# Adaptive layer-norm causal attention block with rotary embedding and output projection

A Trainium2 kernel in raw Bass, and a series of changes to it. Each change is traced through the code, then its result is given.

The kernel runs a causal attention block over batches and over groups of four heads, on hand-written instruction queues for the sync, Pool, Scalar, Vector and PE engines. For each group, four chunks of 512 positions go through the QKV products in PSUM, a rotary turn in `xr` and `xw`, a split into two fp16 halves in `half`, and transfers that stack the halves into `qk`. While the 40 attention steps of group G run, the score maxima of group G + 1 are formed in three ring banks, following a plan that `unit_plan` computes at build time. Output projections, normalisations of finished batches and the head of the next batch are threaded into the same steps. Counting semaphores such as `x_evac`, `turned`, `hi_done`, `lo_done`, `ring_full` and `ring_free` order the queues against each other.

## The inputs

The reference program's inputs, by name, type and shape:

~~~text
L0_attn_x: float32 [4, 2048, 512]
L0_attn_W_qkv: float32 [512, 1536]
L0_attn_b_qkv: float32 [1536]
L0_attn_W_proj: float32 [512, 512]
L0_attn_b_proj: float32 [512]
L0_ffn_attn_mask: bool [2048, 2048]
L0_ffn_Wg: float32 [512, 16]
L0_ffn_Wq: float32 [16, 512, 64]
L0_ffn_bq: float32 [16, 64]
L0_ffn_Wkv: float32 [16, 512, 128]
L0_ffn_bkv: float32 [16, 128]
L0_ffn_Wo: float32 [16, 64, 512]
L0_ffn_bo: float32 [512]
L0_ffn_ln_g: float32 [512]
L0_ffn_ln_b: float32 [512]
L0_c: float32 [4, 512]
L0_wmod: float32 [512, 3072]
~~~

## The kernel

This version passes the check below. Parts that the changes do not touch are left out, as marked.

~~~python
from contextlib import ExitStack
import concourse.bass as bass
from concourse import mybir
ALU = mybir.AluOpType
ACT = mybir.ActivationFunctionType
AX = mybir.AxisListType
F32 = mybir.dt.float32
F16 = mybir.dt.float16
BF16 = mybir.dt.bfloat16
P = 128
EPS = 1e-5
W_SCALE = 64.0
M_SCALE = 256.0
MASKED = -1e30
def wait_value(count):
    return max(count, 0) if isinstance(count, int) else count
def adaln_block_kernel(nc, x, w_qkv, b_qkv, w_proj, b_proj, ln_g, ln_b, c, w_mod, b_cols, rope, out):
    B, T, C = x.shape
    N_QKV = w_qkv.shape[1]
    HS = 32
    H = C // HS
    HG = P // HS
    NG = H // HG
    KC = C // P
    NT = T // P
    QC = 512
    TPC = QC // P
    NC_ = T // QC
    GW = HG * 3 * HS
    R = 3 * HS
    RM = R + 2
    SCALE = float(HS) ** -0.5
    STEPS = [(cq, kt) for cq in range(NC_) for kt in range(TPC * (cq + 1))]
    UNITS = [(qt, kc) for qt in range(NT) for kc in range(qt // TPC + 1)]
    NS = len(STEPS)
    assert len(UNITS) == NS
    PAIRS = [s for s, (cq, kt) in enumerate(STEPS) if kt < TPC * cq and kt % 2 == 0]
    NP = len(PAIRS)
    LEAVE = {cq: max(i for i, (q, _) in enumerate(STEPS) if q == cq) + 1 for cq in range(NC_ - 1)}
    LEAVE[NC_ - 1] = -1
    FAST = {"leave": 0, 0: 1, 1: 1, 2: 2, 3: 2, "norm": 2, "high": 3, "low": 4, "store": 5}
    LATE = {0: 2, 1: 2, 2: 3, 3: 3, "norm": 3, "high": 4, "low": 4, "store": 5}
    SLOW = {"leave": 0, 0: 1, 1: 2, 2: 3, 3: 4, "norm": 4, "high": 5, "low": 6, "store": 7}
    def leaving(s, stage, own):
        for cq, at in LEAVE.items():
            steps = LATE if cq == NC_ - 1 else FAST if own else SLOW
            if stage in steps and at + steps[stage] == s:
                return cq
        return None
    T0 = (NT - NT // 3 - 1) // 2
    HEAD_AT = {6 + 2 * k: k for k in range(NT)}
    OWN_AT = {start + 2 * k: TPC * cq + k for cq, start in enumerate((12, 20, 31)) for k in range(TPC)}
    def tail_at(g, first, last):
        if first:
            return {}
        if g < 2:
            return {s: g * T0 + k for k, s in enumerate((2, 8, 16, 24, 30))}
        if g == (2 if last else 3):
            return {s: 2 * T0 + k for k, s in enumerate((2, 8, 14, 20, 26, 30))}
        return {}
    def head_at(g, last):
        return HEAD_AT if g == 2 and not last else {}
    def own_at(g, last):
        return OWN_AT if g == NG - 1 and last else {}
    def product_load(s, tail, head):
        def width(s):
            cq, kt = STEPS[s]
            return (TPC - max(kt - TPC * cq, 0)) / TPC
        load = 4 * width(s)
        if s > 0:
            load += 4.2 * width(s - 1)
            if STEPS[s - 1][1] >= TPC * STEPS[s - 1][0]:
                load += 4.2 * width(s - 1)
        return load + 4.2 * (s - 3 in PAIRS) + 6 * (s in tail) + 2 * (s in head)
    def vector_load(s, tail, head):
        load = 2.4 * sum(leaving(s, part, False) is not None for part in range(TPC))
        load += sum(c * (s - at in tail) for at, c in ((0, 1.7), (2, 2.2), (4, 4), (6, 2.2), (8, 4)))
        return load + 2.7 * (s in head) + 2.2 * (s + 2 in head) + (s + 1 in head)
    def unit_plan(tail, head):
        fits = lambda r: [min(5, max(0, r * product_load(s, tail, head) - vector_load(s, tail, head))) for s in range(NS)]
        r = 0.0
        while sum(fits(r)) < NS * HG:
            r += 0.01
        plan, k, done = [], 0, 0.0
        for room in fits(r):
            done += room
            upto = min(NS * HG, k + 5, int(done + 0.5))
            plan.append([(i // HG, i % HG) for i in range(k, upto)])
            k = upto
        assert k == NS * HG
        return plan
    RING = NG * NS * HG + 2 * NT
    ot_d = nc.dram_tensor("attn_out_T", (B, P, NG, 2, T), F16, kind="Internal").ap()
    mod_d = nc.dram_tensor("modulation", (B, 8, C), F32, kind="Internal").ap()
    w16_d = nc.dram_tensor("w_qkv_halves", (P, 2, KC, N_QKV), F16, kind="Internal").ap()
    with ExitStack() as ctx:
        def sb(name, shape, dt):
            return ctx.enter_context(nc.sbuf_tensor(name, shape, dt))
        def sem(name):
            return ctx.enter_context(nc.semaphore(name))
        hT = sb("hT", [P, 2, KC, T], F16)
# ... lines 102 to 104 left out
        v32 = sb("v32", [P, 2, NT, HG * HS], F32)
        prob = sb("prob", [P, 3, 2, 2, QC], F32)
        psum2 = sb("psum2", [P, 2, 2, QC], F32)
        bc = sb("bc", [P, 6, C], F32)
        bv = sb("bv", [P, HG * HS], F32)
        bqk = sb("bqk", [P, NG * 2], F32)
        turn = sb("turn", [P, 2, 2, QC], F32)
        xs = sb("xs", [P, 2, C], F32)
        wk = sb("wk", [P, 2, C], F32)
# ... lines 114 to 159 left out
        NBK = 3
        ps_scores = [ctx.enter_context(nc.psum_tensor(f"ps_scores{i}", [P, QC], F32)) for i in range(NBK)]
        ps_out = ctx.enter_context(nc.psum_tensor("ps_out", [P, QC], F32))
        ps_den = ctx.enter_context(nc.psum_tensor("ps_den", [P, QC], F32))
        ring = [ctx.enter_context(nc.psum_tensor(f"ring{i}", [P, QC], F32)) for i in range(NBK)]
        mod_banks = ps_scores + [ps_out, ps_den, ring[2]]
        c_ld, w_ld, wm_ld, row_ld, rope_ld = (sem(n) for n in ("c_ld", "w_ld", "wm_ld", "row_ld", "rope_ld"))
        w_hi, wqkv_split, wproj_split, w_st = (sem(n) for n in ("w_hi", "wqkv_split", "wproj_split", "w_st"))
        consts, silu_e, silu_done, mod_mm, mod_row, mod_st, scale_rows = (
            sem(n) for n in ("consts", "silu_e", "silu_done", "mod_mm", "mod_row", "mod_st", "scale_rows"))
        turn_done, turn_free = sem("turn_done"), sem("turn_free")
        col_ld, bc_ld, ot_dma = (sem(n) for n in ("col_ld", "bc_ld", "ot_dma"))
        x_ld, ot_ld, out_dma = ([sem(f"{n}{i}") for i in range(2)] for n in ("x_ld", "ot_ld", "out_dma"))
        wg_ld = sem("wg_ld")
        head_stat, head_rstd, head_norm, head_scaled, head_hi, head_done = (
            sem(n) for n in ("head_stat", "head_rstd", "head_norm", "head_scaled", "head_hi", "head_done"))
        qk_mm, v_mm, x_evac, v_evac, sin_done, turned, hi_done, lo_done = (
            sem(n) for n in ("qk_mm", "v_mm", "x_evac", "v_evac", "sin_done", "turned", "hi_done", "lo_done"))
        turn_ld = [sem(f"turn_ld{i}") for i in range(2)]
        stack_dma = [sem(f"stack_dma{i}") for i in range(2)]
        ring_full, ring_free = sem("ring_full"), sem("ring_free")
        max_split, max_turned, max_rows, max_dma = (
            sem(n) for n in ("max_split", "max_turned", "max_rows", "max_dma"))
        scores_done, exp_done, prob_used, pair_sum, pair_used = (
            sem(n) for n in ("scores_done", "exp_done", "prob_used", "pair_sum", "pair_used"))
        sums_left, recip_done, out_normed, out_hi, out_split, end_split = (
            sem(n) for n in ("sums_left", "recip_done", "out_normed", "out_hi", "out_split", "end_split"))
        tail_x_bias, tail_x1_sum, tail_stats1, tail_rstd1, tail_x1_shift, tail_stats2, tail_rstd2, tail_done = (
            sem(n) for n in ("tail_x_bias", "tail_x1_sum", "tail_stats1", "tail_rstd1", "tail_x1_shift",
                             "tail_stats2", "tail_rstd2", "tail_done"))
        def job_base(b):
            return NT // 2 if isinstance(b, int) and b == 0 else NT * b
# ... lines 192 to 196 left out
        assert NC_ == 4 and NBK == 3
        def job(G, c, kind):
            return 2 * (NC_ * G + c) + kind
        def batches(body):
# ... lines 201 to 205 left out
        def _(sp):
            def load_x(b, t, to=None):
                if not isinstance(b, int):
                    sp.wait_ge(mod_st, 32)
                sp.dma_start(xs[:, t % 2, :] if to is None else to, x[b, t * P:(t + 1) * P, :]).then_inc(x_ld[t % 2], 16)
            def load_columns(b):
                with nc.allow_non_contiguous_dma(reason="a batch's columns of the modulation, 1024 words"):
# ... lines 213 to 227 left out
            for i, row in enumerate((b_proj, ln_g, ln_b)):
                sp.dma_start(prow[:, i, :], row.rearrange("(a n) -> a n", a=1).to_broadcast([B, C])).then_inc(row_ld, 16)
            sp.dma_start(bqk[:], b_cols).then_inc(rope_ld, 16)
            sp.wait_ge(wqkv_split, 1)
            sp.dma_start(w16_d, stage_w16).then_inc(w_st, 16)
# ... lines 233 to 244 left out
            sp.wait_ge(mod_st, 32)
            def load_turn(S):
                if S >= 2:
                    sp.wait_ge(turned, 2 * (S - 1))
                c = S % NC_
                sp.dma_start(turn[:, S % 2], rope[:, :, c * QC:(c + 1) * QC]).then_inc(turn_ld[S % 2], 16)
            def stack_halves(G, c, kind):
                j = job(G, c, kind)
                sp.wait_ge(lo_done, j + 1)
                for r, a in enumerate((0, 0, 1) if kind == 0 else (0, 1, 0)):
                    sp.dma_start(qk[r * HS:(r + 1) * HS, G % 2, kind, :, c * QC:(c + 1) * QC],
                                 half[:, kind, a, :]).then_inc(stack_dma[kind], 16)
            def qkv(G, before):
                for c in range(NC_):
                    if c > 0:
                        stack_halves(G, c - 1, 1)
                    if G < NG * B - 1 or c < NC_ - 1:
                        load_turn(NC_ * G + c + 1)
                    if c == 0 and before is not None:
                        maxima_rows(before, before % 2)
                    stack_halves(G, c, 0)
                stack_halves(G, NC_ - 1, 1)
            def maxima_rows(G, par):
                sp.wait_ge(max_rows, G + 1)
                for i in range(2):
                    sp.dma_start(qk[R + i:R + i + 1, par, 0, :, :].rearrange("p h (t q) -> p (h t) q", q=P),
                                 mrow[i * HG * NT:(i + 1) * HG * NT, :]).then_inc(max_dma, 16)
            def tail_loads(b, t, xs_use, count):
                Z = NT * b + t
# ... lines 274 to 296 left out
            def body(b, first, last):
                for g in range(NG):
                    if last and g == NG - 1:
                        maxima_rows(NG * b + g, g % 2)
                    else:
                        qkv(NG * b + g + 1, NG * b + g)
                    if not (last and g >= NG - 2):
                        sp.wait_ge(v_evac, NC_ * (NG * b + g + 2))
                        load_group((g + 2) % NG)
                    tail, head, own = tail_at(g, first, last), head_at(g, last), own_at(g, last)
                    for s in range(NS):
                        cq = leaving(s, "store", bool(own))
                        if cq == NC_ - 1 and g == 0 and not first:
                            store_ot(b - 1, NG - 1, cq)
                        elif cq is not None and not (cq == NC_ - 1 and g == 0):
                            store_ot(b, g - (cq == NC_ - 1), cq)
                        if s + 2 in tail:
                            t = tail[s + 2]
                            Z = NT * (b - 1) + t
                            if t < 2 or (t < 2 * T0 + 2 and t >= 2 * T0 and not last):
                                tail_loads(b - 1, t, head_norm, NT * (b + 1 + (t > 1)))
                            else:
                                tail_loads(b - 1, t, tail_done, Z - 1)
                        if s - 9 in tail:
                            store_out(b - 1, tail[s - 9])
                        if s + 2 in own:
                            tail_loads(b, own[s + 2], tail_done, NT * b + own[s + 2] - 1)
                        if s - 2 in own:
                            store_out(b, own[s - 2])
                        if own and s == NS - 2:
                            sp.wait_ge(pair_used, NP * (NG * B - 1))
                            sp.wait_ge(tail_x_bias, NT * B - TPC)
                            for t in range(NT - TPC, NT):
                                load_x(B - 1, t, end_x[:, t - (NT - TPC), :])
                            end_attention(NT - TPC)
                        if s == 0 and head:
                            load_columns(b + 1)
                        if s + 5 in head:
                            t = head[s + 5]
                            if t >= 2 or first:
                                sp.wait_ge(head_norm, NT * (b + 1) + t - 1)
                            elif t == 0:
                                sp.wait_ge(tail_done, NT * (b - 1) + 2 * T0)
                            load_x(b + 1, t)
            def store_ot(b, g, cq):
                sp.wait_ge(out_split, NC_ * (NG * b + g) + cq + 1)
                sp.wait_ge(mod_st, 32)
                sp.dma_start(ot_d[b, :, g, :, cq * QC:(cq + 1) * QC], ot16[:]).then_inc(ot_dma, 16)
            load_turn(0)
            qkv(0, None)
# ... lines 347 to 354 left out
        def _(pool):
# ... lines 356 to 372 left out
            def inv_std(dst, src):
                pool.tensor_tensor(vare[:, 0, :], src[:, 1:2], eps_t[:], ALU.add)
                pool.drain()
                return pool.tensor_tensor(dst, vare[:, 0, :], neg_half[:], ALU.pow)
            def head_tile(b, t):
                pool.wait_ge(head_stat, NT * b + t + 1)
                inv_std(rstd[:, t % 2, :], mv[:, t % 2, :]).then_inc(head_rstd, 1)
            def sines(G, c, kind):
                j = job(G, c, kind)
                S = NC_ * G + c
                pool.wait_ge(turn_ld[S % 2], 16 * (S // 2 + 1))
                pool.wait_ge(x_evac, j + 1)
                pool.tensor_tensor(xw[:, j % 2, :], xw[:, j % 2, :], turn[:, S % 2, 1, :], ALU.mult).then_inc(sin_done, 1)
            def head_low(b, t):
                pool.wait_ge(head_hi, NT * b + t + 1)
                pool.tensor_tensor(hT[:, 1, :, t * P:(t + 1) * P], x1[:, t % 2, :].rearrange("p (k q) -> p k q", k=KC),
                                   hT[:, 0, :, t * P:(t + 1) * P], ALU.subtract).then_inc(head_done, 1)
            def add_pair(G, j):
                s = PAIRS[j]
                for p in range(2):
                    pool.wait_ge(exp_done, HG * (NS * G + s + 1) + 2 * p + 2)
                    pool.wait_ge(pair_used, wait_value(NP * G + j))
                    pool.tensor_tensor(psum2[:, p], prob[:, s % 3, p], prob[:, (s + 1) % 3, p],
                                       ALU.add).then_inc(pair_sum, 1)
            def out_norm(G, cq):
                pool.wait_ge(recip_done, TPC * (NC_ * G + cq + 1))
                pool.tensor_tensor(osum[:], osum[:], dsum[:], ALU.mult).then_inc(out_normed, 1)
            def out_low(G, cq):
                pool.wait_ge(out_hi, NC_ * G + cq + 1)
                pool.tensor_tensor(ot16[:, 1, :], osum[:], ot16[:, 0, :],
                                   ALU.subtract).then_inc(out_split, 1)
            def tail_x(b, t, job):
                if t == 0:
                    pool.wait_ge(bc_ld, 16 * (b + 1))
                x_, _, _ = tail_buffers(b, t)
                pool.wait_ge(x_ld[t % 2], 16 * (job + 1))
                pool.tensor_tensor(x_, x_, bc[:, 1, :], ALU.add).then_inc(tail_x_bias, 1)
            def tail_stage(b, t, stage, use, job):
                Z = NT * b + t
                i = t % 2
                if stage == 0:
                    tail_x(b, t, job)
                    pool.drain()
                    pool.wait_ge(ring_free, use + 1)
                    pool.wait_ge(out_dma[i], 16 * (NT // 2 * b + t // 2))
                    pool.tensor_tensor(x1[:, i, :], wk[:, i, :], xs[:, i, :], ALU.add).then_inc(tail_x1_sum, 1)
                elif stage == 1:
                    tail_inverse1(b, t)
                elif stage == 3:
                    tail_inverse2(b, t)
                pool.drain()
            def tail_inverse1(b, t):
                pool.wait_ge(tail_stats1, NT * b + t + 1)
                inv_std(rstd[:, t % 2, :], mv[:, t % 2, :]).then_inc(tail_rstd1, 1)
                x_, _, x1_ = tail_buffers(b, t)
                pool.tensor_tensor(x_, x1_, bc[:, 5, :], ALU.add).then_inc(tail_x1_shift, 1)
            def tail_inverse2(b, t):
                pool.drain()
                pool.wait_ge(tail_stats2, NT * b + t + 1)
                inv_std(rstd2[:, t % 2, :], mv2[:, t % 2, :]).then_inc(tail_rstd2, 1)
            for t in range(NT + 1):
                if t < NT:
                    pool.drain()
                    head_tile(0, t)
                if t >= 1:
                    head_low(0, t - 1)
            for c in range(NC_):
                for kind in range(2):
                    sines(0, c, kind)
            for par in range(2):
                pool.drain()
                pool.memset(qk[R:RM, par, 1, :, :], M_SCALE)
            pool.drain().then_inc(scale_rows, 1)
            def body(b, first, last):
                jobs = job_base(b)
                n = 0
                bank0 = ring_first(b)
                for g in range(NG):
                    G = NG * b + g
                    nxt = not (last and g == NG - 1)
                    if nxt:
                        for c in range(NC_):
                            for kind in range(2):
                                sines(G + 1, c, kind)
                    pool.drain()
                    tail, head, own = tail_at(g, first, last), head_at(g, last), own_at(g, last)
                    plan = unit_plan(tail, head)
                    uses = {}
                    for s in range(NS):
                        if nxt:
                            n += len(plan[s])
                        if s in tail:
                            uses[tail[s]] = ring_base(b) + n
                        n += (s in tail) + (s in head) + (s in own)
                        if s - 1 in PAIRS and nxt:
                            add_pair(G, PAIRS.index(s - 1))
                        for stage in (0, 1, 3):
                            if s - 2 * stage in tail:
                                t = tail[s - 2 * stage]
                                job = jobs + t // 2 + (NT // 2 if t >= 2 * T0 and not last else 0)
                                tail_stage(b - 1, t, stage, uses[t], job)
                        if s in own:
                            tail_x(b, own[s], jobs + NT // 2 + own[s] // 2)
                        if s - 1 in own:
                            tail_inverse1(b, own[s - 1])
                        if s - 2 in own:
                            tail_inverse2(b, own[s - 2])
                            pool.drain()
                        if s + 2 in head:
                            head_tile(b + 1, head[s + 2])
                            pool.drain()
                        if s - 1 in head:
                            head_low(b + 1, head[s - 1])
                        for stage, out_stage in (("norm", out_norm), ("low", out_low)):
                            cq = leaving(s, stage, bool(own))
                            if cq is not None and not (cq == NC_ - 1 and g == 0 and first):
                                out_stage(G - (cq == NC_ - 1), cq)
# ... lines 490 to 499 left out
        def _(act):
            act.wait_ge(c_ld, 16 * KC)
            act.activation(eT[:], cT[:], ACT.Exp, scale=-1.0).then_inc(silu_e, 1)
            act.wait_ge(w_ld, 32)
            act.activation(stage_w16[:, 0], stage_wqkv, ACT.Copy, scale=W_SCALE).then_inc(w_hi, 1)
            act.activation(wp16[:, 0], stage_wproj, ACT.Copy, scale=W_SCALE).then_inc(w_hi, 1)
            act.wait_ge(col_ld, 32)
            act.wait_ge(wproj_split, 1)
            for t in range(NT):
# ... lines 509 to 511 left out
                for k in range(KC):
                    scaled = act.activation(x1[:, t % 2, k * P:(k + 1) * P], ring[t % NBK][:, k * P:(k + 1) * P],
                                            ACT.Identity, bias=colmod[:, 0, k:k + 1], scale=colmod[:, 1, k:k + 1])
                scaled.then_inc(turn_free, 1)
                act.drain()
                act.copy(hT[:, 0, :, t * P:(t + 1) * P],
                         x1[:, t % 2, :].rearrange("p (k q) -> p k q", k=KC)).then_inc(head_hi, 1)
            def leave_qk(G, g, c, kind):
                j = job(G, c, kind)
                act.wait_ge(qk_mm, j + 1)
                act.wait_ge(lo_done, wait_value(j - 1))
                bias = bqk[:, 2 * g + kind:2 * g + kind + 1]
                for lo in (0, P // 2):
                    hi = P // 2 - lo
                    act.activation(xw[lo:lo + P // 2, j % 2, :], ps_scores[kind][hi:hi + P // 2, :], ACT.Identity,
                                   bias=bias[hi:hi + P // 2, :], scale=1.0 / W_SCALE)
                act.activation(xr[:, j % 2, :], ps_scores[kind][:, :], ACT.Identity, bias=bias,
                               scale=1.0 / W_SCALE).then_inc(x_evac, 1)
            def high(G, c, kind):
                j = job(G, c, kind)
                act.wait_ge(turned, j + 1)
                act.wait_ge(stack_dma[kind], 48 * (NC_ * G + c))
                act.copy(half[:, kind, 0, :], xr[:, j % 2, :]).then_inc(hi_done, 1)
            def qkv(G, g, before):
                for c in range(NC_):
                    leave_qk(G, g, c, 0)
                    if c > 0:
                        high(G, c - 1, 1)
                    leave_qk(G, g, c, 1)
                    if c == 0 and before is not None:
                        maxima(before)
                    high(G, c, 0)
                high(G, NC_ - 1, 1)
            def maxima(G):
                act.wait_ge(max_turned, G + 1)
                act.wait_ge(max_dma, 32 * G)
                act.copy(mrow[:], ring[0][:, 0:P // 2].bitcast(F16)).then_inc(max_rows, 1)
            act.wait_ge(rope_ld, 16)
            qkv(0, 0, None)
            def body(b, first, last):
                for g in range(NG):
                    G = NG * b + g
                    nxt = not (last and g == NG - 1)
                    if nxt:
                        qkv(G + 1, (g + 1) % NG, G)
                    else:
                        maxima(G)
                    for s, (cq, kt) in enumerate(STEPS):
                        w = QC - P * max(kt - TPC * cq, 0)
                        S = NS * G + s
                        for h in range(HG):
                            p = h // 2
                            act.wait_ge(scores_done, HG * S + h + 1)
                            act.wait_ge(prob_used, wait_value(S - 2 if s >= 3 else NS * G))
                            if s < 3:
                                act.wait_ge(pair_sum, wait_value(2 * NP * G))
                            elif nxt and (s - 3 in PAIRS or s - 4 in PAIRS):
                                j = PAIRS.index(s - 3 if s - 3 in PAIRS else s - 4)
                                act.wait_ge(pair_sum, 2 * (NP * G + j) + p + 1)
                            act.activation(prob[:, s % 3, p, h % 2, 0:w], ps_scores[(HG * s + h) % NBK][:, 0:w], ACT.Exp,
                                           scale=SCALE).then_inc(exp_done, 1)
                        if s - 1 in head_at(g, last):
                            head_high(b + 1, head_at(g, last)[s - 1])
                        own = own_at(g, last)
                        out = leaving(s, "leave", bool(own))
                        if out is not None:
                            leave(G, out)
                        out = leaving(s, "high", bool(own))
                        if out is not None and not (out == NC_ - 1 and g == 0 and first):
                            out_high(G - (out == NC_ - 1), out)
                    leave(G, NC_ - 1)
            def head_high(b, t):
                act.wait_ge(head_scaled, NT * (b - 1) + t + 1)
                act.copy(hT[:, 0, :, t * P:(t + 1) * P],
                         x1[:, t % 2, :].rearrange("p (k q) -> p k q", k=KC)).then_inc(head_hi, 1)
# ... lines 587 to 598 left out
        def _(dve):
            def head_stats(b, t, job):
                dve.wait_ge(x_ld[t % 2], 16 * (job + 1))
                dve.wait_ge(head_rstd, wait_value(NT * b + t - 1))
                dve.bn_stats(stats[:, t % 2, :], xs[:, t % 2, :])
                dve.drain()
                dve.bn_aggr(mv[:, t % 2, :], stats[:, t % 2, :]).then_inc(head_stat, 1)
            def head_normed(b, t):
                dve.wait_ge(head_rstd, NT * b + t + 1)
                dve.tensor_scalar(wk[:, t % 2, :], xs[:, t % 2, :], mv[:, t % 2, 0:1], rstd[:, t % 2, :],
                                  ALU.subtract, ALU.mult).then_inc(head_norm, 1)
            dve.wait_ge(silu_e, 1)
            dve.tensor_scalar(eT[:], eT[:], 1.0, None, ALU.add)
            dve.drain()
            dve.reciprocal(eT[:], eT[:])
            dve.drain()
            dve.tensor_tensor(cT[:], cT[:], eT[:], ALU.mult).then_inc(silu_done, 1)
            dve.wait_ge(w_ld, 32)
            for i, (st, dst, done) in enumerate(((stage_wqkv, stage_w16, wqkv_split), (stage_wproj, wp16, wproj_split))):
                dve.wait_ge(w_hi, i + 1)
                dve.scalar_tensor_tensor(dst[:, 1], st, W_SCALE, dst[:, 0], ALU.mult, ALU.subtract).then_inc(done, 1)
            for t in range(2):
                head_stats(0, t, 0)
# ... lines 622 to 658 left out
            def head_evac(b, t, use, n):
# ... lines 660 to 666 left out
                src = ring[n % NBK][:, :].rearrange("p (k q) -> p k q", k=KC)
                for k in range(KC):
                    normed = dve.tensor_scalar(h32[:, k, :], src[:, k, :], colmod[:, 1, k:k + 1], colmod[:, 0, k:k + 1],
                                               ALU.mult, ALU.add)
                normed.then_inc(ring_free, 1)
                dve.drain().then_inc(head_scaled, 1)
            def cosines(G, c, kind):
                j = job(G, c, kind)
                S = NC_ * G + c
                dve.wait_ge(turn_ld[S % 2], 16 * (S // 2 + 1))
                dve.wait_ge(x_evac, j + 1)
                dve.tensor_tensor(xr[:, j % 2, :], xr[:, j % 2, :], turn[:, S % 2, 0, :], ALU.mult)
            def turned_sum(G, c, kind):
                j = job(G, c, kind)
                dve.drain()
                dve.wait_ge(sin_done, j + 1)
                dve.tensor_tensor(xr[:, j % 2, :], xr[:, j % 2, :], xw[:, j % 2, :], ALU.add).then_inc(turned, 1)
            def low(G, c, kind):
                j = job(G, c, kind)
                dve.wait_ge(hi_done, j + 1)
                dve.tensor_tensor(half[:, kind, 1, :], xr[:, j % 2, :], half[:, kind, 0, :], ALU.subtract).then_inc(lo_done, 1)
            def leave_v(G, c):
                dve.wait_ge(v_mm, NC_ * G + c + 1)
                bias = bv[:].rearrange("p (o n) -> p o n", o=1).to_broadcast([P, TPC, P])
                dve.scalar_tensor_tensor(v32[:, G % 2, TPC * c:TPC * (c + 1), :],
                                         ps_scores[2][:].rearrange("p (t n) -> p t n", t=TPC), 1.0 / W_SCALE, bias,
                                         ALU.mult, ALU.add).then_inc(v_evac, 1)
            def qkv(G):
                for c in range(NC_):
                    cosines(G, c, 0)
                    turned_sum(G, c, 0)
                    cosines(G, c, 1)
                    low(G, c, 0)
                    turned_sum(G, c, 1)
                    leave_v(G, c)
                    low(G, c, 1)
            def unit_max(h, u, use, n):
                qt, kc = UNITS[u]
                w = min(QC, P * (qt + 1) - QC * kc)
                dve.wait_ge(ring_full, use + 1)
                dve.tensor_reduce(mpart[:, h, qt, kc:kc + 1], ring[n % NBK][:, 0:w], AX.X, ALU.max).then_inc(ring_free, 1)
            def maxima(G):
                dve.drain()
                dve.wait_ge(max_turned, wait_value(G))
                dve.tensor_reduce(nmax[:], mpart[:].rearrange("p h t k -> p (h t) k"), AX.X, ALU.max, negate=True)
                dve.drain()
                dve.tensor_scalar(nm16[:, 0, :], nmax[:], 1.0 / M_SCALE, None, ALU.mult)
                dve.drain()
                dve.scalar_tensor_tensor(nm16[:, 1, :], nmax[:], 1.0 / M_SCALE, nm16[:, 0, :], ALU.mult,
                                         ALU.subtract).then_inc(max_split, 1)
            def out_reciprocal(G, cq, part):
                dve.wait_ge(sums_left, NC_ * G + cq + 1)
                cols = slice(part * P, (part + 1) * P)
                dve.reciprocal(dsum[:, cols], dsum[:, cols]).then_inc(recip_done, 1)
            def out_parts(G, g, s, parts, first, own):
# ... lines 722 to 725 left out
            def tail_product(b, t, use, n):
                dve.wait_ge(ring_full, use + 1)
                if t >= 2:
                    dve.wait_ge(tail_done, NT * b + t - 1)
                dve.tensor_tensor(wk[:, t % 2, :], ring[n % NBK][:, :], bc[:, 0, :], ALU.mult).then_inc(ring_free, 1)
            def tail_stage(b, t, stage):
                Z = NT * b + t
                i = t % 2
                if stage == 1:
                    dve.wait_ge(tail_x1_sum, Z + 1)
                    dve.bn_stats(stats[:, i, :], x1[:, i, :])
                    dve.drain()
                    dve.bn_aggr(mv[:, i, :], stats[:, i, :]).then_inc(tail_stats1, 1)
                elif stage == 2:
                    dve.wait_ge(tail_rstd1, Z + 1)
                    dve.scalar_tensor_tensor(wk[:, i, :], x1[:, i, :], mv[:, i, 0:1], bc[:, 2, :], ALU.subtract, ALU.mult)
                    dve.drain()
                    dve.scalar_tensor_tensor(wk[:, i, :], wk[:, i, :], rstd[:, i, :], bc[:, 3, :], ALU.mult, ALU.add)
                    dve.drain()
                elif stage == 3:
                    dve.bn_stats(stats[:, i, :], wk[:, i, :])
                    dve.drain()
                    dve.bn_aggr(mv2[:, i, :], stats[:, i, :]).then_inc(tail_stats2, 1)
                else:
                    tail_third(b, t)
            def tail_first(b, t, use, n):
                x_, wk_, x1_ = tail_buffers(b, t)
                Z = NT * b + t
# ... lines 754 to 757 left out
                dve.wait_ge(tail_x_bias, Z + 1)
                dve.tensor_tensor(wk_, ring[n % NBK][:, :], bc[:, 0, :], ALU.mult).then_inc(ring_free, 1)
                dve.drain()
                dve.tensor_tensor(x1_, wk_, x_, ALU.add)
# ... lines 762 to 765 left out
            def tail_second(b, t):
# ... lines 767 to 770 left out
                dve.drain()
                dve.scalar_tensor_tensor(wk_, wk_, rstd[:, i, :], bc[:, 3, :], ALU.mult, ALU.add)
                dve.drain()
                dve.bn_stats(stats[:, i, :], wk_)
                dve.drain()
                dve.bn_aggr(mv2[:, i, :], stats[:, i, :]).then_inc(tail_stats2, 1)
            def tail_third(b, t):
# ... lines 778 to 780 left out
                dve.wait_ge(tail_x1_shift, NT * b + t + 1)
                dve.scalar_tensor_tensor(wk_, wk_, mv2[:, i, 0:1], bc[:, 4, :], ALU.subtract, ALU.mult)
                dve.drain()
                dve.scalar_tensor_tensor(x1_, wk_, rstd2[:, i, :], x_, ALU.mult, ALU.add).then_inc(tail_done, 1)
            for t in range(2, NT):
                head_stats(0, t, t // 2)
                dve.wait_ge(turn_done, t - 1)
                head_normed(0, t)
            qkv(0)
            for u in range(NS):
                for h in range(HG):
                    unit_max(h, u, HG * u + h, HG * u + h)
            maxima(0)
            def body(b, first, last):
                jobs = job_base(b)
                base = ring_base(b)
                n = 0
                bank0 = ring_first(b)
                for g in range(NG):
                    G = NG * b + g
                    nxt = not (last and g == NG - 1)
                    if nxt:
                        qkv(G + 1)
                    tail, head, own = tail_at(g, first, last), head_at(g, last), own_at(g, last)
                    plan = unit_plan(tail, head)
                    for s in range(NS):
                        units = plan[s] if nxt else []
                        for u, h in units[:2]:
                            unit_max(h, u, base + n, bank0 + n)
                            n += 1
                        for stage in range(1, 5):
                            if s - 2 * stage in tail:
                                tail_stage(b - 1, tail[s - 2 * stage], stage)
                        if s + 1 in head:
                            head_normed(b + 1, head[s + 1])
                        out_parts(G, g, s, (0, 2), first, bool(own))
                        for u, h in units[2:3]:
                            unit_max(h, u, base + n, bank0 + n)
                            n += 1
                        if s + 2 in head:
                            first_job = jobs if first else jobs + T0
                            head_stats(b + 1, head[s + 2], first_job + head[s + 2] // 2)
                        out_parts(G, g, s, (1, 3), first, bool(own))
                        for u, h in units[3:]:
                            unit_max(h, u, base + n, bank0 + n)
                            n += 1
                        if s in tail:
                            tail_product(b - 1, tail[s], base + n, bank0 + n)
                            n += 1
                        if s in own:
                            tail_first(b, own[s], base + n, bank0 + n)
                            n += 1
                        if s - 1 in own:
                            tail_second(b, own[s - 1])
                        if s - 2 in own:
                            tail_third(b, own[s - 2])
                        if s in head:
                            head_evac(b + 1, head[s], base + n, bank0 + n)
                            n += 1
                    if nxt:
                        maxima(G + 1)
                return n + bank0
# ... lines 843 to 863 left out
        def _(pe):
# ... lines 865 to 882 left out
            def qkv(G, before):
                pe.wait_ge(wg_ld, 32 * (G + 1))
                for c in range(NC_):
                    for kind in range(2):
                        qk_job(G, c, kind)
                    if c == 0 and before is not None:
                        turn_maxima(before)
                    v_job(G, c)
            def qk_job(G, c, kind):
                if c > 0:
                    pe.wait_ge(x_evac, job(G, c - 1, kind) + 1)
                i = 0
                for a, w in ((0, 0), (0, 1), (1, 0)):
                    for k in range(KC):
                        mm = pe.matmul(ps_scores[kind][:, :], wg[:, w, k, kind * P:(kind + 1) * P],
                                       hT[:, a, k, c * QC:(c + 1) * QC], start=(i == 0), stop=(i == 3 * KC - 1))
                        i += 1
                mm.then_inc(qk_mm, 1)
            def v_job(G, c):
                if c > 0:
                    pe.wait_ge(v_evac, NC_ * G + c)
                for t in range(TPC * c, TPC * (c + 1)):
                    i = 0
                    for a, w in ((0, 0), (0, 1), (1, 0)):
                        for k in range(KC):
                            mm = pe.matmul(ps_scores[2][:, (t % TPC) * P:(t % TPC + 1) * P], hT[:, a, k, t * P:(t + 1) * P],
                                           wg[:, w, k, 2 * P:3 * P], start=(i == 0), stop=(i == 3 * KC - 1))
                            i += 1
                mm.then_inc(v_mm, 1)
            def unit_scores(G, h, u, use, n):
                qt, kc = UNITS[u]
# ... lines 914 to 996 left out
            def body(b, first, last):
                base = ring_base(b)
                n = 0
                bank0 = ring_first(b)
                for g in range(NG):
                    G = NG * b + g
                    par = g % 2
                    nxt = not (last and g == NG - 1)
                    if nxt:
                        if g == NG - 1:
                            pe.wait_ge(head_done, NT * (b + 2))
                        qkv(G + 1, G)
                    else:
                        turn_maxima(G)
                    pe.wait_ge(max_rows, G + 1)
                    pe.wait_ge(max_dma, 32 * (G + 1))
                    if g == 0:
                        pe.wait_ge(scale_rows, 1)
                    tail, head, own = tail_at(g, first, last), head_at(g, last), own_at(g, last)
                    plan = unit_plan(tail, head)
                    for s in range(NS + 1):
                        units = plan[s] if s < NS and nxt else []
                        for place in range(5):
                            if place < 4 and s < NS:
                                if s == 0 and place < 2 and nxt:
                                    pe.wait_ge(x_evac, job(G + 1, NC_ - 1, place) + 1)
                                if s == 0 and place == 2 and nxt:
                                    pe.wait_ge(v_evac, NC_ * (G + 2))
                                scores(G, par, s, place)
                            if place == (3 if s > 1 and STEPS[s - 1][1] == 0 else 2) and s > 0:
                                values(G, par, s - 1, nxt)
                            if place == 3 and s > 0:
                                denominators(G, s - 1, nxt)
                            if place < len(units):
                                u, h = units[place]
                                unit_scores(G + 1, h, u, base + n, bank0 + n)
                                n += 1
                        if s in tail or s in own:
                            proj(b if s in own else b - 1, own[s] if s in own else tail[s], base + n, bank0 + n)
                            n += 1
                        if s in head:
                            head_turn(b + 1, head[s], base + n, bank0 + n)
                            n += 1
                return n + bank0
# ... lines 1041 to 1044 left out
_INS = ["L0_attn_x", "L0_attn_W_qkv", "L0_attn_b_qkv", "L0_attn_W_proj", "L0_attn_b_proj", "L0_ffn_ln_g",
# ... lines 1046 to 1062 left out
def kernel(**inputs):
# ... lines 1064 to 1075 left out
    for name, value in named:
        a = _np.ascontiguousarray(value)
        arrays[f"in_{name}_dram"] = a
        args.append(nc.dram_tensor(f"in_{name}_dram", a.shape, _mybir.dt.from_np(a.dtype), kind="ExternalInput").ap())
    out = nc.dram_tensor("out_0_dram", inputs["L0_attn_x"].shape, _mybir.dt.float32, kind="ExternalOutput").ap()
# ... lines 1081 to 1084 left out
~~~

## The check

Each version is built for the chip and then run in the instruction-level simulator with its race detector on. The run must end, and the outputs must be finite and agree with the reference within bounds. A version can fail by a data race (a PSUM bank conflict among them), a semaphore race, a deadlock, NaN or inf, wrong values, a read of memory that it has not written, or a refusal by the build. The simulator fills memory that was never written with NaN and refuses most reads of bytes that still belong to an earlier tile.

## Change 1, to the kernel above

This one passes the check and is taken as given; some later changes start from it.

~~~diff
--- before.py
+++ after.py
@@ -175,7 +175,7 @@
             sem(n) for n in ("head_stat", "head_rstd", "head_norm", "head_scaled", "head_hi", "head_done"))
         qk_mm, v_mm, x_evac, v_evac, sin_done, turned, hi_done, lo_done = (
             sem(n) for n in ("qk_mm", "v_mm", "x_evac", "v_evac", "sin_done", "turned", "hi_done", "lo_done"))
-        turn_ld = [sem(f"turn_ld{i}") for i in range(2)]
+        swap_dma, turn_ld = ([sem(f"{n}{i}") for i in range(2)] for n in ("swap_dma", "turn_ld"))
         stack_dma = [sem(f"stack_dma{i}") for i in range(2)]
         ring_full, ring_free = sem("ring_full"), sem("ring_free")
         max_split, max_turned, max_rows, max_dma = (
~~~

## Change 2, on top of change 1

~~~diff
--- before.py
+++ after.py
@@ -248,6 +248,11 @@
                     sp.wait_ge(turned, 2 * (S - 1))
                 c = S % NC_
                 sp.dma_start(turn[:, S % 2], rope[:, :, c * QC:(c + 1) * QC]).then_inc(turn_ld[S % 2], 16)
+            def swap_partners(G, c, kind):
+                j = job(G, c, kind)
+                sp.wait_ge(x_evac, j + 1)
+                for i in range(2):
+                    sp.dma_start(xw[i::2, j % 2, :], xr[1 - i::2, j % 2, :]).then_inc(swap_dma[j % 2], 16)
             def stack_halves(G, c, kind):
                 j = job(G, c, kind)
                 sp.wait_ge(lo_done, j + 1)
@@ -256,10 +261,12 @@
                                  half[:, kind, a, :]).then_inc(stack_dma[kind], 16)
             def qkv(G, before):
                 for c in range(NC_):
+                    swap_partners(G, c, 0)
                     if c > 0:
                         stack_halves(G, c - 1, 1)
                     if G < NG * B - 1 or c < NC_ - 1:
                         load_turn(NC_ * G + c + 1)
+                    swap_partners(G, c, 1)
                     if c == 0 and before is not None:
                         maxima_rows(before, before % 2)
                     stack_halves(G, c, 0)
@@ -381,7 +388,7 @@
                 j = job(G, c, kind)
                 S = NC_ * G + c
                 pool.wait_ge(turn_ld[S % 2], 16 * (S // 2 + 1))
-                pool.wait_ge(x_evac, j + 1)
+                pool.wait_ge(swap_dma[j % 2], 32 * (j // 2 + 1))
                 pool.tensor_tensor(xw[:, j % 2, :], xw[:, j % 2, :], turn[:, S % 2, 1, :], ALU.mult).then_inc(sin_done, 1)
             def head_low(b, t):
                 pool.wait_ge(head_hi, NT * b + t + 1)
@@ -520,12 +527,7 @@
                 j = job(G, c, kind)
                 act.wait_ge(qk_mm, j + 1)
                 act.wait_ge(lo_done, wait_value(j - 1))
-                bias = bqk[:, 2 * g + kind:2 * g + kind + 1]
-                for lo in (0, P // 2):
-                    hi = P // 2 - lo
-                    act.activation(xw[lo:lo + P // 2, j % 2, :], ps_scores[kind][hi:hi + P // 2, :], ACT.Identity,
-                                   bias=bias[hi:hi + P // 2, :], scale=1.0 / W_SCALE)
-                act.activation(xr[:, j % 2, :], ps_scores[kind][:, :], ACT.Identity, bias=bias,
+                act.activation(xr[:, j % 2, :], ps_scores[kind][:, :], ACT.Identity, bias=bqk[:, 2 * g + kind:2 * g + kind + 1],
                                scale=1.0 / W_SCALE).then_inc(x_evac, 1)
             def high(G, c, kind):
                 j = job(G, c, kind)
@@ -674,7 +676,7 @@
                 j = job(G, c, kind)
                 S = NC_ * G + c
                 dve.wait_ge(turn_ld[S % 2], 16 * (S // 2 + 1))
-                dve.wait_ge(x_evac, j + 1)
+                dve.wait_ge(swap_dma[j % 2], 32 * (j // 2 + 1))
                 dve.tensor_tensor(xr[:, j % 2, :], xr[:, j % 2, :], turn[:, S % 2, 0, :], ALU.mult)
             def turned_sum(G, c, kind):
                 j = job(G, c, kind)
~~~

The change fills xw by two DMAs from xr over alternate partitions, in place of two activations from ps_scores, and makes sines and cosines wait on swap_dma. Two things are to be checked: whether cosines overwrites xr only after both DMAs of that job have read it, and whether rows i::2 and 1 - i::2 pair each row with the partner that the rope table and weight layout expect.

Each of job j's two transfers adds 16 to `swap_dma[j % 2]`, so jobs of one parity bring 32 apiece and `32 * (j // 2 + 1)` is the full count through job j. Job j + 2 cannot fill it early, because its `leave_qk` waits on `lo_done` at j + 1, behind job j's `turned_sum`. `cosines` therefore overwrites `xr[:, j % 2, :]` after both transfers have read it, and this place holds.

The removed activations wrote `xw[lo:lo + P // 2, j % 2, :]` from the other 64 rows, so row p received row (p + 64) % 128. The transfers with i = 0 and i = 1 exchange even and odd rows: row 0 receives row 1 where it needs row 64.

`stack_halves` spreads 128 source rows over 32 partitions times 4 heads, so row p is channel p // 4 of head p % 4. Row 64 is channel 16 of row 0's own head; row 1 is channel 0 of another head. The sine table and the weights are unchanged. `turned_sum` thus adds another head's value times the sine, and queries, keys and scores come out finite but wrong.

Verdict: it gives wrong values.

Result: the version gave wrong values.

~~~text
output 0 (4, 2048, 512): relative error 1.285e+00 (under 2e-2 is asked for); farthest at (2, 756, 483): 11.171576499938965 for -14.688194274902344
~~~

## Change 3, to the kernel above

~~~diff
--- before.py
+++ after.py
@@ -73,7 +73,7 @@
                 load += 4.2 * width(s - 1)
         return load + 4.2 * (s - 3 in PAIRS) + 6 * (s in tail) + 2 * (s in head)
     def vector_load(s, tail, head):
-        load = 2.4 * sum(leaving(s, part, False) is not None for part in range(TPC))
+        load = 0.5 * (leaving(s, "recip", False) is not None)
         load += sum(c * (s - at in tail) for at, c in ((0, 1.7), (2, 2.2), (4, 4), (6, 2.2), (8, 4)))
         return load + 2.7 * (s in head) + 2.2 * (s + 2 in head) + (s + 1 in head)
     def unit_plan(tail, head):
@@ -92,6 +92,7 @@
     RING = NG * NS * HG + 2 * NT
     ot_d = nc.dram_tensor("attn_out_T", (B, P, NG, 2, T), F16, kind="Internal").ap()
     mod_d = nc.dram_tensor("modulation", (B, 8, C), F32, kind="Internal").ap()
+    rows_d = nc.dram_tensor("sum_inverses", (HG, QC), F32, kind="Internal").ap()
     w16_d = nc.dram_tensor("w_qkv_halves", (P, 2, KC, N_QKV), F16, kind="Internal").ap()
     with ExitStack() as ctx:
         def sb(name, shape, dt):
~~~

The change replaces the reciprocal term of vector_load by a smaller one keyed on a stage "recip", and declares a DRAM tensor rows_d. Two things are to be checked: whether leaving gives a defined result for "recip" at every step so that unit_plan still reaches k == NS * HG, and whether the PE, Vector and Pool queues agree on ring uses and can meet their waits under the resulting plan.

`leaving` returns a chunk only `if stage in steps`, and neither `LATE` nor `SLOW` has a key "recip". It returns None at every step, so the new term is 0 and only the remaining loads shape the plan. In `fits` each of the 40 rooms grows with r up to 5, so their sum can reach 200 and the loop stops once it reaches 160. No room exceeds 5, so `k + 5` never cuts off `int(done + 0.5)`, and k ends at 160.

The PE, Vector and Pool queues call `unit_plan(tail, head)` with the same arguments and get the same list. Each counts a step's units first, then its tail or own tile, then its head tile, so the use numbers in `ring_full` and `ring_free` agree.

The Vector queue reaches part 0 of a chunk at least one step after the Scalar queue's `leave`. Of the ring banks, PE work up to that earlier step needs only those freed by units and tiles that the Vector queue has already passed, whatever the number of units. `rows_d` is 4 * 512 * 4 = 8192 bytes of DRAM that are neither read nor written.

Verdict: it passes the check.

Result: the version passed the check.

## Change 4, on top of change 1

~~~diff
--- before.py
+++ after.py
@@ -248,6 +248,12 @@
                     sp.wait_ge(turned, 2 * (S - 1))
                 c = S % NC_
                 sp.dma_start(turn[:, S % 2], rope[:, :, c * QC:(c + 1) * QC]).then_inc(turn_ld[S % 2], 16)
+            def swap_partners(G, c, kind):
+                j = job(G, c, kind)
+                sp.wait_ge(x_evac, j + 1)
+                for lo in (0, P // 2):
+                    hi = P // 2 - lo
+                    sp.dma_start(xw[lo:lo + P // 2, j % 2, :], xr[hi:hi + P // 2, j % 2, :]).then_inc(swap_dma[j % 2], 16)
             def stack_halves(G, c, kind):
                 j = job(G, c, kind)
                 sp.wait_ge(lo_done, j + 1)
@@ -256,10 +262,12 @@
                                  half[:, kind, a, :]).then_inc(stack_dma[kind], 16)
             def qkv(G, before):
                 for c in range(NC_):
+                    swap_partners(G, c, 0)
                     if c > 0:
                         stack_halves(G, c - 1, 1)
                     if G < NG * B - 1 or c < NC_ - 1:
                         load_turn(NC_ * G + c + 1)
+                    swap_partners(G, c, 1)
                     if c == 0 and before is not None:
                         maxima_rows(before, before % 2)
                     stack_halves(G, c, 0)
@@ -381,7 +389,7 @@
                 j = job(G, c, kind)
                 S = NC_ * G + c
                 pool.wait_ge(turn_ld[S % 2], 16 * (S // 2 + 1))
-                pool.wait_ge(x_evac, j + 1)
+                pool.wait_ge(swap_dma[j % 2], 32 * (j // 2 + 1))
                 pool.tensor_tensor(xw[:, j % 2, :], xw[:, j % 2, :], turn[:, S % 2, 1, :], ALU.mult).then_inc(sin_done, 1)
             def head_low(b, t):
                 pool.wait_ge(head_hi, NT * b + t + 1)
@@ -674,7 +682,7 @@
                 j = job(G, c, kind)
                 S = NC_ * G + c
                 dve.wait_ge(turn_ld[S % 2], 16 * (S // 2 + 1))
-                dve.wait_ge(x_evac, j + 1)
+                dve.wait_ge(swap_dma[j % 2], 32 * (j // 2 + 1))
                 dve.tensor_tensor(xr[:, j % 2, :], xr[:, j % 2, :], turn[:, S % 2, 0, :], ALU.mult)
             def turned_sum(G, c, kind):
                 j = job(G, c, kind)
~~~

The change adds swap_partners, two DMAs that copy the halves of xr crosswise into xw, keeps leave_qk's writes of xw, and makes sines and cosines wait on swap_dma. Two things are to be checked: whether leave_qk's writes of xw are complete once x_evac admits the DMAs, and whether the sync queue reaches each swap without waiting in stack_halves or load_turn on work that needs it.

`leave_qk` runs three activations: two write the halves of `xw`, and the third writes `xr` and carries `x_evac`. The Trainium skill's page "PSUM — Partial Sum Buffer" calls ScalarE's queue strict FIFO, and `sines` in the version it starts from reads `xw` behind the same count. `xr[hi:hi + P // 2, j % 2, :]` is the same scale and bias on the same rows of `ps_scores`, so each transfer stores what `xw` already holds. The two transfers add 32 per job, and `cosines` waits for all of it before it overwrites `xr`.

On the sync queue, `swap_partners(G, c, 0)` needs `leave_qk` of job 2c of the group, which waits on lows through chunk c - 1, kind 0. `stack_halves(G, c - 1, 1)` needs chunk c - 1's second `low`, whose swap was issued one chunk earlier. `load_turn` needs `turned` through chunk c - 1.

`swap_partners(G, c, 1)` then waits for a `leave_qk` that waits on lows through chunk c - 1, both kinds, which `stack_halves` has already waited for, and at c = 0 it stands ahead of `maxima_rows`. Every wait points to work already admitted.

Verdict: it passes the check.

Result: the version passed the check.
